# A change to a kernel

A Trainium2 kernel in raw Bass. Each change is traced through the code before it is run; then its result is given, and at the end why.

## The kernel

This version passes the check below. Parts that the changes do not touch are left out, as marked.

~~~python
from contextlib import ExitStack
import concourse.bass as bass
from concourse import mybir
ALU = mybir.AluOpType
ACT = mybir.ActivationFunctionType
F32 = mybir.dt.float32
F32R = mybir.dt.float32r
I32 = mybir.dt.int32
U32 = mybir.dt.uint32
BF16 = mybir.dt.bfloat16
X = mybir.AxisListType.X
P = 128
EPS = 1e-5
NEG = -1e30
PAD = -3e38
TOPK = 2
STAGES = 10
RING = 8
GROUP = 4
BY_ACT = 1
SUMS = (4, 3)
LAST = 2
def decoder_layer_program(nc, x, ctx, q_mask, Wq, Wk, Wv, Wo, bo, gamma, beta, Ws, W, w, xb, Wcw, bcw,
                          Wcb, bcb, gate_w, gate_b, w1, b1, w2, b2, wg, bg, w3, b3, out):
    B, L, D = x.shape
    T = ctx.shape[1]
    E, _, FF = w1.shape
    C = L // P
    FC = FF // P
    GROUPS = -(-T // GROUP)
    FIRST = T - (GROUPS - 1) * GROUP
    Q4 = 4
    QT = -(-T // Q4)
    QW = P // Q4
    TP = Q4 * QT
    assert D == P and L == C * P and 0 < FIRST <= GROUP and T % Q4 == 1 and QT <= QW
    LN = {}
# ... lines 38 to 41 left out
    XB, WX, WCW, WCB = range(3 * E * FC, 3 * E * FC + 4)
    NROWS = 3 * E * FC + 4
    FULL = L // P
    OVER = (TOPK * L - 2) // P
    NT = E + OVER
    TILES = B * NT
    UP, GATE, DOWN = 0, 2 * FF, 2 * FF + FC * FF
    WCOL = DOWN + FC * D
    BCOL = 3 * FF
    ROW, TOK, PROB = D + 2, D, D + 1
    with ExitStack() as stack:
        def sb(name, shape, dt=F32):
            return stack.enter_context(nc.sbuf_tensor(name, shape, dt))
        def sem(name):
            return stack.enter_context(nc.semaphore(name))
        bank = [stack.enter_context(nc.psum_tensor(f"bank{i}", [P, 512], F32)) for i in range(8)]
        shared = sb("shared", [P, 13 * L])
        def carved(sizes):
            at, views = 0, []
            for size in sizes:
                n = 1
                for k in size:
                    n *= k
                names = "abc"[:len(size)]
                views.append(shared[:, at:at + n].rearrange(
                    f"p ({' '.join(names)}) -> p {' '.join(names)}", **dict(zip(names, size))))
                at += n
            assert at <= 13 * L
            return views
        x_sb, h0, h0bo, xbeta, qE, kE, res, nrm, h0T, qET, kET = carved(
            [(B * C, D), (B, C, D)] + 6 * [(C, D)] + 3 * [(L,)])
# ... lines 73 to 84 left out
        ident = sb("ident", [P, P])
# ... lines 86 to 89 left out
        before = sb("before", [P, P], BF16)
# ... lines 91 to 101 left out
        cols = sb("cols", [P, NROWS])
        ctxT = sb("ctxT", [P, B * T])
        WvT = sb("WvT", [P, P])
        WvWo = sb("WvWo", [P, P])
# ... lines 106 to 110 left out
        stats = sb("stats", [P, C, 6])
# ... lines 112 to 117 left out
        neg_qmax = sb("neg_qmax", [P, B, C])
        qsum = sb("qsum", [P, B, C])
        rq = sb("rq", [P, B, C])
        neg_kmax = sb("neg_kmax", [P, B])
        ksum = sb("ksum", [P, B])
        rk = sb("rk", [P, B])
        AT = sb("AT", [P, B, P])
        Cm = sb("Cm", [P, B, P])
        x1 = sb("x1", [P, B, C, D])
        h1 = sb("h1", [P, B, C, D])
        h1T = sb("h1T", [P, B, L])
        FT = sb("FT", [P, B, L])
# ... lines 130 to 135 left out
        sums = sb("sums", [P, 3, C])
# ... lines 137 to 151 left out
        we = sb("we", [P, C, E])
        weT = sb("weT", [E, L])
        used = sb("used", [P, C + 1, E], BF16)
# ... lines 155 to 167 left out
        owner = sb("owner", [1, B, OVER], I32)
# ... lines 169 to 176 left out
        sent = [nc.dram_tensor(f"sent{b}", [NT * P, ROW], F32, kind="Internal").ap() for b in range(B)]
        total = [[nc.dram_tensor(f"total{b}_{i}", [L + P, D], F32, kind="Internal").ap() for i in range(SUMS[b])]
                 for b in range(B)]
        SUMMED = [NT if b + 1 < B else NT - LAST for b in range(B)]
        PADS = 16 * (B + sum(SUMS))
# ... lines 182 to 199 left out
            sem(n) for n in ("zeroed", "ident_ready", "consts_ready", "rstd_ready", "pool_rows"))
        route_ready, pad_ready, second_rows, tokens_ready = (
            sem(n) for n in ("route_ready", "pad_ready", "second_rows", "tokens_ready"))
        chain = sem("vector_chain")
        var_ready = sem("var_ready")
        v = {n: sem("v_" + n) for n in (
            "cols", "WvT", "WvWo", "txt", "h0", "neg_kmax", "neg_qmax", "kE", "AT", "C", "h1", "added",
            "centred", "mask", "rhoT", "exp_in", "wsbs_pre", "x2", "h2", "h2T", "dtop", "probs", "used", "slot", "owner",
            "over_cols", "z", "hT", "we", "weT", "start", "match", "rows", "att", "first")}
        copied = {n: sem("copied_" + n) for n in ("h0T", "qET", "h1T", "FT")}
        a = {n: sem("a_" + n) for n in (
            "kexp", "qexp", "tanh", "att", "wsbs", "etop", "x2b", "s", "y")}
        t = {n: sem("t_" + n) for n in (
            "cols", "WvWo", "txt", "h0T", "q", "k", "kE", "qET", "AT", "C", "out", "h1T", "FT", "rhoT",
            "rho", "h2T", "gate", "rank", "hT", "up", "g", "y", "over_cols", "weT", "b3", "sum")}
        block = stack.enter_context(nc.Block())
        def text_group(g):
            b, k = divmod(g, GROUPS)
            return b, FIRST + (k - 1) * GROUP if k else 0, GROUP if k else FIRST, g % RING
        def rows_by_act(g):
            return 0 if g >= GROUPS + 10 and not from_psum(g) else BY_ACT
        def from_psum(g):
            return GROUPS + 13 <= g < GROUPS + 18
        def sum_rows(b, i):
            return start_rows[:, b] if i == 0 else x2[:, b] if i > TOPK else hrow[:, b, i - 1, :, 0:D]
        def adds_done(g):
            return g - g // GROUPS
        attention_pe = {0: ["kq"], 3: ["kE"], 4: ["AT", "qE", "C"], 5: [5], 9: [8], 10: [9]}
        attention_dve = {(2, 1): [1], (3, 0): ["k"], (3, 1): ["q"], (6, 0): ["kE"], (6, 2): ["r"], (7, 0): ["AT"],
                         (7, 1): ["qE", "C"], (8, 0): [5], (9, 2): [6], (10, 0): [7], (11, 2): [8], (12, 1): ["h1T"],
                         (14, 1): [9]}
        N0 = GROUPS
        end_pe = {N0 + 5: [6, 7], N0 + 7: [9], N0 + 11: [10], N0 + 12: [11, 12]}
        end_act = [{N0 + 3: [1], N0 + 9: [7]}, {N0 + 4: [3]}]
        end_dve = {(N0 + 7, 0): [0], (N0 + 7, 2): ["max"], (N0 + 8, 1): [2, "sums"], (N0 + 9, 0): [4, "stats"],
                   (N0 + 10, 1): [5], (N0 + 11, 0): [6], (N0 + 12, 0): [7, "used"], (N0 + 12, 2): [9, 8, "slots"],
                   (N0 + 13, 0): ["we", "owner"], (N0 + 14, 0): [10], (N0 + 15, 2): [11], (N0 + 17, 1): [12]}
        def positive(value):
            return not (isinstance(value, int) and value <= 0)
        attention_banks = [bank[0:4], bank[4:7] + [bank[3]]]
        end_bank = [bank[6], bank[7]]
        x1_bank, x2_bank = bank[0:2], bank[2:4]
        hT_bank, y_bank, g_bank = bank[4], bank[5], bank[6]
        sum_bank = [end_bank[B - 1], x1_bank[0]]
        SPLIT = 3
# ... lines 245 to 248 left out
        RSTD_AT, ROWS_AT, SCATTER_AT = 1, 3, 5
        LOAD_AT = 8
        TOKENS_AT, FIRST_SUM_AT, MATCH_AT = 20, 25, 26
        @block.sync
        def _(sp):
            def load_x(b):
                sp.dma_start(x_sb[:, b * C:(b + 1) * C, :],
                             x[b].rearrange("(c p) d -> p c d", p=P)).then_inc(x_in[b], 16)
# ... lines 257 to 291 left out
            def load_slots(b):
                sp.wait_ge(scattered[b], 16 * TOPK * C)
                for i, tiles in enumerate((slice(0, SPLIT), slice(SPLIT, NT))):
                    sp.dma_start(hs[:, b, tiles, :],
                                 sent[b][tiles.start * P:tiles.stop * P].rearrange("(j p) n -> p j n", p=P))\
                        .then_inc(slots_in[b][i], 16)
            def store_start(b):
                sp.wait_ge(v["start"], b + 1)
                sp.dma_start(total[b][0][0:L].rearrange("(c p) d -> p c d", p=P), start_rows[:, b])\
                    .then_inc(start_stored[b], 16)
            def copy_weights(b, k):
                sp.wait_ge(v["owner"], 2 * (b + 1))
                e = sp.value_load(owner[0:1, b, k:k + 1], min_val=0, max_val=E - 1)
                if b > 0:
                    sp.wait_ge(t["y"], (b - 1) * NT + E + k + 1)
                sp.dma_start(over_w[:, k, :], wall[:, bass.ds(e * WCOL, WCOL)]).then_inc(over_w_in[b][k], 16)
            def load_sums(b):
                sp.wait_ge(start_stored[b], 16)
                for i in range(SUMS[b]):
                    sp.wait_ge(combined[b][i], 16 * len(range(i, SUMMED[b], SUMS[b])))
                    rows_of = sum_rows(b, i)
                    sp.dma_start(rows_of, total[b][i][0:L].rearrange("(c p) d -> p c d", p=P)).then_inc(sums_in[b], 16)
            def store_rows(b):
                sp.wait_ge(v["rows"], b + 1)
                sp.dma_start(out[b].rearrange("(c p) d -> p c d", p=P), start_rows[:, b]).then_inc(out_stored, 16)
            load_slots(0)
            store_start(0)
            sp.wait_ge(t["rho"], B * GROUPS)
            sp.wait_ge(weights_in, 16 * 4 * E)
            for k in range(OVER):
# ... lines 322 to 332 left out
        def _(pool):
# ... lines 334 to 341 left out
            def rstd_of(var=var_eps, to=rstd):
                nonlocal ln
                pool.wait_ge(var_ready, ln + 1)
                nc.gpsimd.tensor_tensor(to[:], var[:], minus_half[:], ALU.pow)\
                    .then_inc(rstd_ready, 1)
                ln += 1
            def attention_rows(b):
                pool.wait_ge(ln_rows_in, 16 * 3)
                pool.wait_ge(v["h0"], C * (b + 1))
                nc.gpsimd.tensor_tensor(h0bo_of[b], h0[:, b],
                                        ln_rows[:, 0:1, :].broadcast_to([P, C, D]), ALU.add)\
                    .then_inc(pool_rows, 1)
                nc.gpsimd.tensor_tensor(xbeta_of[b], x_sb[:, b * C:(b + 1) * C, :],
                                        ln_rows[:, 2:3, :].broadcast_to([P, C, D]), ALU.add)\
                    .then_inc(pool_rows, 1)
            def route_constants():
                nc.gpsimd.memset(before_f[:], 1.0).then_inc(zeroed, 1)
                nc.gpsimd.memset(lower[:], 1.0).then_inc(zeroed, 1)
                nc.gpsimd.memset(pad_row[:], 0.0).then_inc(zeroed, 1)
                nc.gpsimd.memset(ones_b[:], 1.0).then_inc(route_ready, 1)
                nc.gpsimd.memset(used[:], 0.0).then_inc(route_ready, 1)
                nc.gpsimd.iota(full_i[:], pattern=[[P, FULL]], base=0, channel_multiplier=0)\
                    .then_inc(route_ready, 1)
                nc.gpsimd.iota(row_i[:], pattern=[[0, 1]], base=0, channel_multiplier=1)\
                    .then_inc(route_ready, 1)
                nc.gpsimd.iota(tile_i[:], pattern=[[1, OVER]], base=0, channel_multiplier=0)\
                    .then_inc(route_ready, 1)
                for b in range(B):
                    for k in range(TOPK):
                        nc.gpsimd.iota(hrow[:, b, k, :, TOK].bitcast(I32), pattern=[[P, C]], base=0,
                                       channel_multiplier=1).then_inc(route_ready, 1)
                pool.wait_ge(zeroed, 4)
                nc.gpsimd.affine_select(out=before_f[:], in_=before_f[:], compare_op=ALU.is_ge, fill=0.0,
                                        base=-1, pattern=[[1, P]], channel_multiplier=-1)\
                    .then_inc(route_ready, 1)
                nc.gpsimd.affine_select(out=lower[:], in_=lower[:], compare_op=ALU.is_ge, fill=0.0,
                                        base=-1, pattern=[[1, E], [-1, E]], channel_multiplier=0)\
                    .then_inc(route_ready, 1)
                nc.gpsimd.iota(pad_row[:, TOK:TOK + 1].bitcast(I32), pattern=[[0, 1]], base=L,
                               channel_multiplier=1).then_inc(pad_ready, 2)
            def copy_rows(b):
                pool.wait_ge(v["h2"], b + 1)
                nc.gpsimd.tensor_copy(hrow[:, b, 1, :, 0:D], hrow[:, b, 0, :, 0:D]).then_inc(second_rows, 1)
            def scatter(b):
                pool.wait_ge(pads_stored, PADS)
                pool.wait_ge(route_ready, 7 + TOPK * B)
                pool.wait_ge(second_rows, b + 1)
                pool.wait_ge(v["probs"], b + 1)
                pool.wait_ge(v["slot"], b + 1)
                for k in range(TOPK):
                    for c in range(C):
                        nc.gpsimd.indirect_dma_start(
                            out=sent[b], out_offset=bass.IndirectOffsetOnAxis(ap=slot[:, b, k, c:c + 1], axis=0),
                            in_=hrow[:, b, k, c, :], in_offset=None).then_inc(scattered[b], 16)
            def combine(b, i):
                turn, side = divmod(i, SUMS[b])
                if i == 0:
                    pool.wait_ge(start_stored[b], 16)
                pool.wait_ge(a["y"], b * NT + i + 1)
                if positive(turn):
                    pool.wait_ge(combined[b][side], 16 * turn)
                nc.gpsimd.indirect_dma_start(
                    out=total[b][side],
                    out_offset=bass.IndirectOffsetOnAxis(ap=hs[:, b, i, TOK:TOK + 1].bitcast(U32), axis=0),
                    in_=ys[:, i, :], in_offset=None, compute_op=ALU.add).then_inc(combined[b][side], 16)
# ... lines 407 to 427 left out
            scatter(0)
            pool.wait_ge(t["rho"], B * GROUPS)
            nc.gpsimd.iota(token_i, pattern=[[1, L]], base=0, channel_multiplier=0).then_inc(tokens_ready, 1)
            for i in range(SUMMED[0]):
# ... lines 432 to 440 left out
        @block.scalar
        def _(act):
            for i in (1, 0, 2, 3):
                act.dma_start(wqkvo[:, i, :], (Wq, Wk, Wv, Wo)[i]).then_inc(attn_w_in, 16)
            def attention(b, stage):
                A, Q, K, M = attention_banks[b]
                if stage == 1 and b == 0:
                    act.wait_ge(t["h0T"], b + 1)
                    nc.scalar.copy(h0T[:, :], A[:, :]).then_inc(copied["h0T"], 1)
                if stage == 2:
                    act.wait_ge(t["k"], b + 1)
                    act.wait_ge(v["neg_kmax"], b + 1)
                    nc.scalar.activation(kET[:, :], K[:, :], ACT.Exp, bias=neg_kmax[:, b:b + 1],
                                         accum_out=ksum[:, b:b + 1]).then_inc(a["kexp"], 1)
                    act.wait_ge(v["neg_qmax"], b + 1)
                    for c in range(C):
                        nc.scalar.activation(qE[:, c, :], Q[:, c * P:(c + 1) * P], ACT.Exp,
                                             bias=neg_qmax[:, b, c:c + 1],
                                             accum_out=qsum[:, b, c:c + 1]).then_inc(a["qexp"], 1)
                if stage == 3 and b == 0:
                    act.wait_ge(t["qET"], b + 1)
                    nc.scalar.copy(qET[:, :], Q[:, :]).then_inc(copied["qET"], 1)
                if stage == 8 and b == 0:
                    act.wait_ge(t["h1T"], b + 1)
                    nc.scalar.copy(h1T[:, b, :], M[:, :]).then_inc(copied["h1T"], 1)
                if stage == 9 and b == 0:
                    act.wait_ge(t["FT"], b + 1)
                    act.wait_ge(v["cols"], 1)
                    act.wait_ge(small_in, 16 * 2)
                    nc.scalar.activation(FT[:, b, :], A[:, :], ACT.Identity, bias=cols[:, XB:XB + 1])\
                        .then_inc(copied["FT"], 1)
            def tanh_group(g, end=()):
                b, t0, n, slot = text_group(g)
                by_act = rows_by_act(g)
                if g == GROUPS:
                    act.wait_ge(copied["FT"], 2)
                if g >= RING:
                    act.wait_ge(t["rho"], g - RING + 1)
                for i in range(n - by_act, n):
                    last = nc.scalar.activation(ring[:, slot, i, :], FT[:, b, :], ACT.Tanh,
                                                bias=txtT[:, b * T + t0 + i:b * T + t0 + i + 1])
                for stage in end:
                    cross_end(0, stage)
                if n > by_act:
                    act.wait_ge(v["added"], adds_done(g))
                    last = nc.scalar.activation(ring[:, slot, 0:n - by_act, :], ring[:, slot, 0:n - by_act, :],
                                                ACT.Tanh)
                last.then_inc(a["tanh"], 1)
            def cross_end(b, stage):
                if stage == 1:
                    act.wait_ge(v["exp_in"], b + 1)
                    nc.scalar.activation(att[:, 0, :, :], rho[:].rearrange("p c q i -> p c (q i)"),
                                         ACT.Exp).then_inc(a["att"], 1)
                if stage == 3:
                    act.wait_ge(v["wsbs_pre"], b + 1)
                    nc.scalar.activation(wsbs[:, b, 0, :], wsbs_pre[:, 0, :], ACT.Tanh, bias=small[:, E:E + 1])
                    nc.scalar.activation(wsbs[:, b, 1, :], wsbs_pre[:, 1, :], ACT.Tanh,
                                         bias=small[:, E + 1:E + 2]).then_inc(a["wsbs"], 1)
                if stage == 7:
                    act.wait_ge(v["dtop"], b + 1)
                    nc.scalar.activation(etop[:], dtop[:], ACT.Exp).then_inc(a["etop"], 1)
            def bias_col(n, row, c):
                b, i = divmod(n, NT)
                if i < E:
                    return cols[:, row * E * FC + i * FC + c:row * E * FC + i * FC + c + 1]
                return over_cols[:, b, row * FC + c, i - E:i - E + 1]
            def up_part(n):
                b, i = divmod(n, NT)
                act.wait_ge(t["up"], 2 * n + 1)
                if i == E:
                    act.wait_ge(v["over_cols"], b + 1)
                if positive(n - 1):
                    act.wait_ge(v["z"], n - 1)
                for c in range(FC):
                    last = nc.scalar.activation(x2b[:, n % 2, c, :], x2_bank[n % 2][:, c * P:(c + 1) * P], ACT.Identity,
                                                bias=bias_col(n, 1, c))
                last.then_inc(a["x2b"], 1)
            def silu_part(n):
                act.wait_ge(t["g"], n + 1)
                if positive(n - 1):
                    act.wait_ge(t["y"], n - 1)
                for c in range(FC):
                    last = nc.scalar.activation(s[:, n % 2, c, :], g_bank[:, c * P:(c + 1) * P], ACT.Silu,
                                                bias=bias_col(n, 2, c))
                last.then_inc(a["s"], 1)
            def y_part(n):
                b, i = divmod(n, NT)
                act.wait_ge(t["y"], n + 1)
                if positive(b):
                    act.wait_ge(combined[b - 1][i % SUMS[b - 1]], 16 * (i // SUMS[b - 1] + 1))
                if i < SUMMED[b]:
                    nc.scalar.activation(ys[:, i, :], y_bank[:, 0:D], ACT.Copy,
                                         scale=hs[:, b, i, PROB:PROB + 1]).then_inc(a["y"], 1)
                else:
                    nc.scalar.copy(ys[:, i, :], y_bank[:, 0:D]).then_inc(a["y"], 1)
            for stage in range(STAGES):
                attention(0, stage)
            act.wait_ge(copied["FT"], 1)
            act.wait_ge(v["txt"], 1)
            for g in range(GROUPS):
                if g == 4:
                    attention(1, 2)
                tanh_group(g)
            for g in range(GROUPS, B * GROUPS):
                for stage in end_act[0].get(g, []):
                    cross_end(0, stage)
                tanh_group(g, end_act[1].get(g, []))
            up_part(0)
# ... lines 549 to 560 left out
        def _(pe):
            def transposed(out_ap, in_ap, k):
                return nc.tensor.transpose(out_ap, in_ap, ident[0:k, 0:k])
            def attention(b, stage):
                A, Q, K, M = attention_banks[b]
                if stage == 1:
                    for c in range(C):
                        pe.wait_ge(v["h0"], C * b + c + 1)
                        mm = transposed(A[:, c * P:(c + 1) * P], h0[:, b, c, :], P)
                    mm.then_inc(t["h0T"], 1)
                if stage == "kq":
                    pe.wait_ge(copied["h0T"], b + 1)
                    nc.tensor.matmul(K[:, :], wqkvo[:, 1, :], h0T[:, :], start=True, stop=True)\
                        .then_inc(t["k"], 1)
                    for c in range(C):
                        mm = nc.tensor.matmul(Q[:, c * P:(c + 1) * P], h0T[:, c * P:(c + 1) * P],
                                              wqkvo[:, 0, :], start=True, stop=True)
                    mm.then_inc(t["q"], 1)
                if stage == "kE":
                    pe.wait_ge(a["kexp"], b + 1)
                    for c in range(C):
                        mm = transposed(A[:, c * P:(c + 1) * P], kET[:, c * P:(c + 1) * P], P)
                    mm.then_inc(t["kE"], 1)
                if stage == "qE":
                    pe.wait_ge(a["qexp"], C * (b + 1))
                    for c in range(C):
                        mm = transposed(Q[:, c * P:(c + 1) * P], qE[:, c, :], P)
                    mm.then_inc(t["qET"], 1)
                if stage == "AT":
                    pe.wait_ge(v["kE"], b + 1)
                    for c in range(C):
                        mm = nc.tensor.matmul(K[:, 0:P], h0[:, b, c, :], kE[:, c, :],
                                              start=(c == 0), stop=(c == C - 1))
                    mm.then_inc(t["AT"], 1)
                if stage == "C":
                    pe.wait_ge(v["AT"], b + 1)
                    nc.tensor.matmul(K[:, P:2 * P], AT[:, b, :], WvWo[:], start=True, stop=True)\
                        .then_inc(t["C"], 1)
                if stage == 5:
                    pe.wait_ge(copied["qET"], b + 1)
                    pe.wait_ge(v["C"], b + 1)
                    for c in range(C):
                        mm = nc.tensor.matmul(A[:, c * P:(c + 1) * P], qET[:, c * P:(c + 1) * P],
                                              Cm[:, b, :], start=True, stop=True)
                    mm.then_inc(t["out"], 1)
                if stage == 8:
                    for c in range(C):
                        pe.wait_ge(v["h1"], C * b + c + 1)
                        mm = transposed(M[:, c * P:(c + 1) * P], h1[:, b, c, :], P)
                    mm.then_inc(t["h1T"], 1)
                if stage == 9:
                    pe.wait_ge(copied["h1T"], b + 1)
                    nc.tensor.matmul(A[:, :], xw[:, 1, :], h1T[:, b, :], start=True, stop=True)\
                        .then_inc(t["FT"], 1)
            def score_group(g):
                b, t0, n, slot = text_group(g)
                pe.wait_ge(a["tanh"], g + 1)
                if b and t0 == 0:
                    pe.wait_ge(v["rhoT"], b)
                for i in range(n):
                    q, row = (t0 + i) % Q4, (t0 + i) // Q4
                    mm = nc.tensor.matmul(bank[7][q * QW:(q + 1) * QW, :],
                                          w_pad[:, QW - 1 - row:2 * QW - 1 - row],
                                          ring[:, slot, i, :], start=(row == 0),
                                          stop=(t0 + i + Q4 >= T))
                mm.then_inc(t["rho"], 1)
            def cross_end(b, stage):
                R = end_bank[b]
# ... lines 629 to 645 left out
                if stage == 9:
                    pe.wait_ge(v["used"], b + 1)
                    ranks = R[:, P:P + (C + 1) * E]
                    nc.tensor.matmul(ranks, before[:], used[:].rearrange("p c e -> p (c e)"),
# ... lines 650 to 655 left out
                if stage == 11:
                    pe.wait_ge(v["we"], b + 1)
                    pe.wait_ge(v["slot"], b + 1)
                    pe.wait_ge(v["over_cols"], b + 1)
# ... lines 660 to 669 left out
            def over_bias(b):
                R = end_bank[b]
                pe.wait_ge(v["owner"], 2 * (b + 1))
                pe.wait_ge(bias_in, 16 * 4)
                for r in range(3 * FC):
                    mm = nc.tensor.matmul(R[:, 2 * P + r * OVER:2 * P + (r + 1) * OVER],
                                          bias_rows[:, r * P:(r + 1) * P], owns[:, b, :], start=True, stop=True)
                mm.then_inc(t["over_cols"], 1)
            def weights(n, at, size):
                b, i = divmod(n, NT)
                if i < E:
                    return wall[:, i * WCOL + at:i * WCOL + at + size]
                return over_w[:, i - E, at:at + size]
            def tile_hT(n):
                b, i = divmod(n, NT)
                if i in (0, SPLIT):
                    pe.wait_ge(slots_in[b][int(i >= SPLIT)], 16)
                if positive(n):
                    pe.wait_ge(v["hT"], n)
                transposed(hT_bank[:, 0:P], hs[:, b, i, 0:D], P).then_inc(t["hT"], 1)
            def tile_up(n):
                b, i = divmod(n, NT)
                pe.wait_ge(v["hT"], n + 1)
                if i >= E:
                    pe.wait_ge(over_w_in[b][i - E], 16)
                if positive(n - 1):
                    pe.wait_ge(v["z"], n - 1)
                for which, acc in ((1, x2_bank[n % 2]), (0, x1_bank[n % 2])):
                    for c in range(FC):
                        mm = nc.tensor.matmul(acc[:, c * P:(c + 1) * P], weights(n, which * FF + c * P, P),
                                              hT[:, n % 2, :], start=True, stop=True)
                    mm.then_inc(t["up"], 1)
            def tile_gate(n):
                pe.wait_ge(v["z"], n + 1)
                if positive(n):
                    pe.wait_ge(a["s"], n)
                for c in range(FC):
                    for k in range(FC):
                        mm = nc.tensor.matmul(g_bank[:, c * P:(c + 1) * P],
                                              weights(n, GATE + k * FF + c * P, P), z[:, n % 2, k, :],
                                              start=(k == 0), stop=(k == FC - 1))
                mm.then_inc(t["g"], 1)
            def tile_down(n):
                b, i = divmod(n, NT)
                pe.wait_ge(a["s"], n + 1)
                if positive(n):
                    pe.wait_ge(a["y"], n)
                for k in range(FC):
                    mm = nc.tensor.matmul(y_bank[:, 0:D], s[:, n % 2, k, :], weights(n, DOWN + k * D, D),
                                          start=(k == 0), stop=(k == FC - 1))
                mm.then_inc(t["y"], 1)
            def keep_clock(n):
                for _ in range(n):
                    transposed(bank[5][:, 0:P], ident[:], P)
            pe.wait_ge(ident_ready, 1)
            keep_clock(28)
            pe.wait_ge(attn_w_in, 64)
            attention(0, 1)
            attention(0, "kq")
            transposed(bank[7][:, 256:384], wqkvo[:, 2, :], P)
            pe.wait_ge(rows_in, 16 * 7)
            transposed(bank[7][:, 0:NROWS], rows[:], NROWS)
            pe.wait_ge(ctx_in, 16)
            for b in range(B):
                mm = transposed(bank[7][:, NROWS + b * T:NROWS + (b + 1) * T], ctx_sb[:, b, :], T)
            mm.then_inc(t["cols"], 1)
            attention(0, "kE")
            pe.wait_ge(v["cols"], 1)
            nc.tensor.matmul(bank[6][:, 0:P], WvT[:], wqkvo[:, 3, :], start=True, stop=True)\
                .then_inc(t["WvWo"], 1)
            attention(0, "AT")
            attention(0, "qE")
            pe.wait_ge(v["WvWo"], 1)
            attention(0, "C")
            attention(0, 5)
            pe.wait_ge(xw_in, 32)
            nc.tensor.matmul(bank[7][:, 0:B * T], xw[:, 0, :], ctxT[:], start=True, stop=True)
            for i, col in enumerate((WCW, WCB)):
                mm = nc.tensor.matmul(bank[7][:, (1 + i) * B * T:(2 + i) * B * T],
                                      cols[:, col:col + 1].broadcast_to([P, P]), ctxT[:],
                                      start=True, stop=True)
            mm.then_inc(t["txt"], 1)
            keep_clock(66)
            attention(0, 8)
            keep_clock(6)
            attention(0, 9)
            keep_clock(36)
            pe.wait_ge(v["txt"], 1)
            attention(1, 1)
            for g in range(GROUPS):
                score_group(g)
                for stage in attention_pe.get(g, []):
                    attention(1, stage)
            cross_end(0, 0)
            for g in range(GROUPS, B * GROUPS - 1):
# ... lines 765 to 775 left out
            def chain_steps(part, n):
                for stage in chain_pe[part].get(n, []):
                    if stage == 10:
                        over_bias(1)
                    else:
                        cross_end(1, stage)
            def tile_sum(n):
                b, i = divmod(n, NT)
                j = i - SUMMED[b]
                pe.wait_ge(v["match"], 1)
                pe.wait_ge(a["y"], n + 1)
                for c in range(C):
                    mm = nc.tensor.matmul(sum_bank[j][:, c * P:(c + 1) * P], match[:, j, c * P:(c + 1) * P], ys[:, i, :],
                                          start=True, stop=True)
                mm.then_inc(t["sum"], 1)
# ... lines 791 to 806 left out
        def _(dve):
            links = 0
            def link(ins):
                nonlocal links
                links += 1
                ins.then_inc(chain, 1)
                dve.wait_ge(chain, links)
            def norm_stats(src, moments=moments, var_eps=var_eps):
                for c in range(C):
                    last = nc.vector.bn_stats(stats[:, c, :], src[:, c, :])
                link(last)
                for c in range(C):
                    last = nc.vector.bn_aggr(moments[:, c, :], stats[:, c, :])
                link(last)
                nc.vector.tensor_scalar(var_eps[:], moments[:, :, 1], EPS, None, ALU.add)\
                    .then_inc(var_ready, 1)
            def norm_apply(which, src, dst, block_done=None, moments=moments, rstd=rstd):
                dve.wait_ge(rstd_ready, LN[which] + 1)
                for c in range(C):
                    last = nc.vector.tensor_scalar(dst[:, c, :], src[:, c, :], moments[:, c, 0:1],
                                                   rstd[:, c:c + 1], ALU.subtract, ALU.mult)
                    if block_done is not None:
                        last.then_inc(block_done, 1)
                return last
            def attention(b, stage):
                A, Q, K, M = attention_banks[b]
# ... lines 833 to 838 left out
                        norm_stats(xs, moments_in1, var_in1)
                if stage == 0:
                    if b == 0:
                        norm_apply(("in", b), xs, h0[:, b], v["h0"])
                    else:
                        norm_apply(("in", b), xs, h0[:, b], v["h0"], moments_in1, rstd_in1)
                if stage == 1 and b > 0:
                    dve.wait_ge(t["h0T"], b + 1)
                    nc.vector.tensor_copy(h0T[:, :], A[:, :]).then_inc(copied["h0T"], 1)
                if stage == "k":
                    dve.wait_ge(t["k"], b + 1)
                    nc.vector.tensor_reduce(neg_kmax[:, b:b + 1], K[:, :], X, ALU.max, negate=True)\
                        .then_inc(v["neg_kmax"], 1)
                if stage == "q":
                    dve.wait_ge(t["q"], b + 1)
                    nc.vector.tensor_reduce(neg_qmax[:, b, :], Q[:, :].rearrange("p (c d) -> p c d", c=C),
                                            X, ALU.max, negate=True).then_inc(v["neg_qmax"], 1)
                if stage == "kE":
                    dve.wait_ge(t["kE"], b + 1)
                    nc.vector.tensor_copy(kE[:].rearrange("p c d -> p (c d)"), A[:, :])\
                        .then_inc(v["kE"], 1)
                if stage == "qE" and b > 0:
                    dve.wait_ge(t["qET"], b + 1)
                    nc.vector.tensor_copy(qET[:, :], Q[:, :]).then_inc(copied["qET"], 1)
                if stage == "r":
                    dve.wait_ge(a["kexp"], b + 1)
                    nc.vector.reciprocal(rk[:, b:b + 1], ksum[:, b:b + 1])
                    dve.wait_ge(a["qexp"], C * (b + 1))
                    link(nc.vector.reciprocal(rq[:, b, :], qsum[:, b, :]))
                if stage == "AT":
                    dve.wait_ge(t["AT"], b + 1)
                    nc.vector.tensor_copy(AT[:, b, :], K[:, 0:P]).then_inc(v["AT"], 1)
                if stage == "C":
                    dve.wait_ge(t["C"], b + 1)
# ... lines 873 to 900 left out
                if stage == "h1T" and b > 0:
                    dve.wait_ge(t["h1T"], b + 1)
                    nc.vector.tensor_copy(h1T[:, b, :], M[:, :]).then_inc(copied["h1T"], 1)
                if stage == 9:
                    if b > 0:
                        nc.vector.tensor_scalar(txtT_xb[:], txtT[:, b * T:(b + 1) * T], cols[:, XB:XB + 1], None, ALU.add)\
                            .then_inc(v["txt"], 1)
                        dve.wait_ge(t["FT"], b + 1)
                        nc.vector.tensor_scalar(FT[:, b, :], A[:, :], cols[:, XB:XB + 1], None,
                                                ALU.add).then_inc(copied["FT"], 1)
            def add_row(g, i):
                b, t0, n, slot = text_group(g)
                if g >= RING and i == 0:
                    dve.wait_ge(t["rho"], g - RING + 1)
                if from_psum(g):
                    ins = nc.vector.tensor_scalar(ring[:, slot, i, :], attention_banks[b][0][:, :],
                                                  txtT_xb[:, t0 + i:t0 + i + 1], None, ALU.add)
                else:
                    ins = nc.vector.tensor_scalar(ring[:, slot, i, :], FT[:, b, :],
                                                  txtT[:, b * T + t0 + i:b * T + t0 + i + 1], None, ALU.add)
                if i == n - rows_by_act(g) - 1:
                    ins.then_inc(v["added"], 1)
            def cross_end(b, stage):
                R = end_bank[b]
                if stage == 0:
                    dve.wait_ge(t["rho"], GROUPS * (b + 1))
                    nc.vector.tensor_copy(rhoT[:], bank[7][:, :]).then_inc(v["rhoT"], 1)
                if stage == "max":
                    dve.wait_ge(t["rhoT"], b + 1)
# ... lines 930 to 1001 left out
                    nc.vector.tensor_tensor(we[:], weighed[:, 0], weighed[:, 1], ALU.add).then_inc(v["we"], 1)
# ... lines 1003 to 1027 left out
                if stage == "owner":
# ... lines 1029 to 1034 left out
                    nc.vector.tensor_copy(owner[:, b, :], owner_f[0:1, :]).then_inc(v["owner"], 1)
                    nc.vector.tensor_scalar(owns[:, b, :], owner_f[:], row_f[:], None, ALU.is_equal)\
                        .then_inc(v["owner"], 1)
                if stage == 11:
                    dve.wait_ge(t["weT"], b + 1)
# ... lines 1040 to 1051 left out
            def match_last():
                b = B - 1
                dve.wait_ge(slots_in[b][1], 16)
                link(nc.vector.tensor_copy(last_token[:], hs[:, b, NT - LAST:NT, TOK].bitcast(I32)))
                for j in range(LAST):
                    ins = nc.vector.tensor_scalar(match[:, j, :], token_f, last_token[:, j:j + 1],
                                                  hs[:, b, NT - LAST + j, PROB:PROB + 1], ALU.is_equal, ALU.mult)
                ins.then_inc(v["match"], 1)
            def add_sums(b):
                dve.wait_ge(sums_in[b], 16 * SUMS[b])
                for i in range(1, SUMS[b]):
                    ins = nc.vector.tensor_tensor(start_rows[:, b], start_rows[:, b], sum_rows(b, i), ALU.add)
                    if i + 1 < SUMS[b] or b + 1 == B:
                        link(ins)
                return ins
            def route_constants():
                dve.wait_ge(route_ready, 7 + TOPK * B)
                nc.vector.tensor_copy(before[:], before_f[:])
                nc.vector.tensor_copy(full_f[:], full_i[:])
                nc.vector.tensor_copy(tile_f[:], tile_i[:])
                link(nc.vector.tensor_copy(row_f[:], row_i[:]))
                nc.vector.tensor_scalar(home[:], expert_id[:], float(P), None, ALU.mult)
                nc.vector.tensor_scalar(over_home[:], expert_id[:], -1.0, float(E - 1), ALU.mult, ALU.add)
            def tile_z(n):
                b, i = divmod(n, NT)
                dve.wait_ge(t["up"], 2 * n + 2)
                dve.wait_ge(a["x2b"], n + 1)
                if positive(n - 1):
                    dve.wait_ge(t["g"], n - 1)
                for c in range(FC):
                    b1_col = cols[:, i * FC + c:i * FC + c + 1] if i < E else over_cols[:, b, c, i - E:i - E + 1]
                    last = nc.vector.scalar_tensor_tensor(out=z[:, n % 2, c, :], in0=x1_bank[n % 2][:, c * P:(c + 1) * P],
                                                          scalar=b1_col, in1=x2b[:, n % 2, c, :],
                                                          op0=ALU.add, op1=ALU.mult)
                last.then_inc(v["z"], 1)
            def tile_hT(n):
                dve.wait_ge(t["hT"], n + 1)
                if positive(n - 1):
                    dve.wait_ge(t["up"], 2 * (n - 1))
                nc.vector.tensor_copy(hT[:, n % 2, :], hT_bank[:, 0:P]).then_inc(v["hT"], 1)
# ... lines 1092 to 1106 left out
            for stage in (1, "k", "q", "kE", "r", "AT", "C", 5, 6, 7, 8, 9):
                attention(0, stage)
                if stage == "q":
                    dve.wait_ge(t["cols"], 1)
                    nc.vector.tensor_copy(cols[:], bank[7][:, 0:NROWS])
                    nc.vector.tensor_copy(ctxT[:], bank[7][:, NROWS:NROWS + B * T])
                    nc.vector.tensor_copy(WvT[:], bank[7][:, 256:384]).then_inc(v["cols"], 1)
                if stage == "AT":
                    dve.wait_ge(v["mask"], 1)
# ... lines 1116 to 1118 left out
                        nc.vector.tensor_scalar(mask_f[:, b, 0, QT - 1:QT], mask_f[:, b, 0, QT - 1:QT],
                                                NEG, None, ALU.mult)
                    dve.wait_ge(consts_ready, 2)
                    nc.vector.tensor_copy(expert_id[:], expert_i[:])
                if stage == "C":
                    attention(1, 0)
                if stage == "kE":
                    dve.wait_ge(t["WvWo"], 1)
                    nc.vector.tensor_copy(WvWo[:], bank[6][:, 0:P]).then_inc(v["WvWo"], 1)
                if stage == 7:
                    dve.wait_ge(v["cols"], 1)
                    nc.vector.tensor_copy(w_pad[:, QW - 1:QW], cols[:, WX:WX + 1])
                    dve.wait_ge(t["txt"], 1)
                    for b in range(B):
                        for i in range(2):
                            at = (1 + i) * B * T + b * T
                            nc.vector.tensor_copy(
                                cwcb[:, i, b, :, 0:QT - 1],
                                bank[7][:, at:at + full].rearrange("p (i q) -> p q i", q=Q4))
                            nc.vector.tensor_copy(cwcb[:, i, b, 0, QT - 1:QT],
                                                  bank[7][:, at + full:at + T])
                    nc.vector.tensor_copy(txtT[:], bank[7][:, 0:B * T]).then_inc(v["txt"], 1)
            dve.wait_ge(v["txt"], 1)
            dve.wait_ge(copied["FT"], 1)
            for g in range(1, GROUPS):
                for i in range(GROUP - BY_ACT):
                    for stage in attention_dve.get((g, i), []):
                        attention(1, stage)
                    if (g, i) == (15, 0):
                        route_constants()
                    add_row(g, i)
            dve.wait_ge(v["txt"], 2)
            for g in range(GROUPS + 1, B * GROUPS):
                for i in range(GROUP - rows_by_act(g)):
                    for stage in end_dve.get((g, i), []):
                        cross_end(0, stage)
                    add_row(g, i)
            tile_hT(0)
# ... lines 1157 to 1181 left out
_INS = ["x", "ctx_1024", "mask_BxS2_ik0", "L0_attn_Wq", "L0_attn_Wk", "L0_attn_Wv", "L0_attn_Wo",
# ... lines 1183 to 1186 left out
def kernel(**inputs):
# ... lines 1188 to 1193 left out
    for name in _INS:
        a = _np.ascontiguousarray(inputs[name])
        arrays[f"in_{name}_dram"] = a
        args.append(nc.dram_tensor(f"in_{name}_dram", a.shape, _mybir.dt.from_np(a.dtype),
                                   kind="ExternalInput").ap())
    out = nc.dram_tensor("out_dram", inputs["x"].shape, _mybir.dt.float32, kind="ExternalOutput").ap()
# ... lines 1200 to 1203 left out
~~~

## The check

Each version is built for the chip and then run in the instruction-level simulator with its race detector on. The run must end, and the outputs must be finite and agree with the reference within bounds. A version can fail by a data race, a semaphore race, a deadlock, NaN or inf, wrong values, a read of memory that it has not written, or a refusal by the build. The simulator fills memory that was never written with NaN and refuses most reads of bytes that still belong to an earlier tile.

## Change 1, to the kernel above

~~~diff
--- before.py
+++ after.py
@@ -203,10 +203,10 @@
         chain = sem("vector_chain")
         var_ready = sem("var_ready")
         v = {n: sem("v_" + n) for n in (
-            "cols", "WvT", "WvWo", "txt", "h0", "neg_kmax", "neg_qmax", "kE", "AT", "C", "h1", "added",
+            "cols", "WvT", "WvWo", "txt", "h0", "neg_kmax", "neg_qmax", "AT", "C", "h1", "added",
             "centred", "mask", "rhoT", "exp_in", "wsbs_pre", "x2", "h2", "h2T", "dtop", "probs", "used", "slot", "owner",
             "over_cols", "z", "hT", "we", "weT", "start", "match", "rows", "att", "first")}
-        copied = {n: sem("copied_" + n) for n in ("h0T", "qET", "h1T", "FT")}
+        copied = {n: sem("copied_" + n) for n in ("h0T", "kE", "qET", "h1T", "FT")}
         a = {n: sem("a_" + n) for n in (
             "kexp", "qexp", "tanh", "att", "wsbs", "etop", "x2b", "s", "y")}
         t = {n: sem("t_" + n) for n in (
@@ -217,23 +217,21 @@
             b, k = divmod(g, GROUPS)
             return b, FIRST + (k - 1) * GROUP if k else 0, GROUP if k else FIRST, g % RING
         def rows_by_act(g):
-            return 0 if g >= GROUPS + 10 and not from_psum(g) else BY_ACT
+            return 0 if g in (GROUPS - 4, GROUPS - 3, 2 * GROUPS - 3, 2 * GROUPS - 2) else BY_ACT
         def from_psum(g):
-            return GROUPS + 13 <= g < GROUPS + 18
+            return GROUPS + 11 <= g < GROUPS + 16
         def sum_rows(b, i):
             return start_rows[:, b] if i == 0 else x2[:, b] if i > TOPK else hrow[:, b, i - 1, :, 0:D]
         def adds_done(g):
             return g - g // GROUPS
-        attention_pe = {0: ["kq"], 3: ["kE"], 4: ["AT", "qE", "C"], 5: [5], 9: [8], 10: [9]}
-        attention_dve = {(2, 1): [1], (3, 0): ["k"], (3, 1): ["q"], (6, 0): ["kE"], (6, 2): ["r"], (7, 0): ["AT"],
-                         (7, 1): ["qE", "C"], (8, 0): [5], (9, 2): [6], (10, 0): [7], (11, 2): [8], (12, 1): ["h1T"],
-                         (14, 1): [9]}
+        attention_pe = {0: [5], 11: [8], 13: [9]}
+        attention_dve = {(6, 2): [5], (9, 1): [6], (12, 1): [7], (14, 0): [8], (15, 1): ["h1T"], (18, 0): [9]}
         N0 = GROUPS
-        end_pe = {N0 + 5: [6, 7], N0 + 7: [9], N0 + 11: [10], N0 + 12: [11, 12]}
+        end_pe = {N0 + 5: [6, 7], N0 + 7: [9], N0 + 14: [10], N0 + 15: [11], N0 + 16: [12]}
         end_act = [{N0 + 3: [1], N0 + 9: [7]}, {N0 + 4: [3]}]
-        end_dve = {(N0 + 7, 0): [0], (N0 + 7, 2): ["max"], (N0 + 8, 1): [2, "sums"], (N0 + 9, 0): [4, "stats"],
-                   (N0 + 10, 1): [5], (N0 + 11, 0): [6], (N0 + 12, 0): [7, "used"], (N0 + 12, 2): [9, 8, "slots"],
-                   (N0 + 13, 0): ["we", "owner"], (N0 + 14, 0): [10], (N0 + 15, 2): [11], (N0 + 17, 1): [12]}
+        end_dve = {(N0 + 7, 0): [0], (N0 + 7, 2): ["max"], (N0 + 8, 2): [2, "sums"], (N0 + 9, 0): [4, "stats"],
+                   (N0 + 10, 0): [5], (N0 + 10, 1): [6], (N0 + 10, 2): [7, "used"], (N0 + 11, 0): [9, 8, "slots"],
+                   (N0 + 16, 0): ["we"], (N0 + 16, 1): ["owner"], (N0 + 18, 0): [10], (N0 + 19, 0): [11], (N0 + 19, 2): [12]}
         def positive(value):
             return not (isinstance(value, int) and value <= 0)
         attention_banks = [bank[0:4], bank[4:7] + [bank[3]]]
@@ -444,7 +442,7 @@
                 act.dma_start(wqkvo[:, i, :], (Wq, Wk, Wv, Wo)[i]).then_inc(attn_w_in, 16)
             def attention(b, stage):
                 A, Q, K, M = attention_banks[b]
-                if stage == 1 and b == 0:
+                if stage == 1:
                     act.wait_ge(t["h0T"], b + 1)
                     nc.scalar.copy(h0T[:, :], A[:, :]).then_inc(copied["h0T"], 1)
                 if stage == 2:
@@ -452,6 +450,10 @@
                     act.wait_ge(v["neg_kmax"], b + 1)
                     nc.scalar.activation(kET[:, :], K[:, :], ACT.Exp, bias=neg_kmax[:, b:b + 1],
                                          accum_out=ksum[:, b:b + 1]).then_inc(a["kexp"], 1)
+                if stage == "kE":
+                    act.wait_ge(t["kE"], b + 1)
+                    nc.scalar.copy(kE[:].rearrange("p c d -> p (c d)"), A[:, :]).then_inc(copied["kE"], 1)
+                if stage == "qexp":
                     act.wait_ge(v["neg_qmax"], b + 1)
                     for c in range(C):
                         nc.scalar.activation(qE[:, c, :], Q[:, c * P:(c + 1) * P], ACT.Exp,
@@ -533,13 +535,15 @@
                                          scale=hs[:, b, i, PROB:PROB + 1]).then_inc(a["y"], 1)
                 else:
                     nc.scalar.copy(ys[:, i, :], y_bank[:, 0:D]).then_inc(a["y"], 1)
-            for stage in range(STAGES):
+            for stage in (1, 2, "qexp", 3):
+                attention(0, stage)
+            for stage in (1, 2, "kE", "qexp"):
+                attention(1, stage)
+            for stage in (8, 9):
                 attention(0, stage)
             act.wait_ge(copied["FT"], 1)
             act.wait_ge(v["txt"], 1)
             for g in range(GROUPS):
-                if g == 4:
-                    attention(1, 2)
                 tanh_group(g)
             for g in range(GROUPS, B * GROUPS):
                 for stage in end_act[0].get(g, []):
@@ -587,7 +591,7 @@
                         mm = transposed(Q[:, c * P:(c + 1) * P], qE[:, c, :], P)
                     mm.then_inc(t["qET"], 1)
                 if stage == "AT":
-                    pe.wait_ge(v["kE"], b + 1)
+                    pe.wait_ge(copied["kE"], b + 1)
                     for c in range(C):
                         mm = nc.tensor.matmul(K[:, 0:P], h0[:, b, c, :], kE[:, c, :],
                                               start=(c == 0), stop=(c == C - 1))
@@ -718,11 +722,11 @@
                     mm = nc.tensor.matmul(y_bank[:, 0:D], s[:, n % 2, k, :], weights(n, DOWN + k * D, D),
                                           start=(k == 0), stop=(k == FC - 1))
                 mm.then_inc(t["y"], 1)
-            def keep_clock(n):
+            def keep_clock(n, free=bank[1]):
                 for _ in range(n):
-                    transposed(bank[5][:, 0:P], ident[:], P)
+                    transposed(free[:, 0:P], ident[:], P)
             pe.wait_ge(ident_ready, 1)
-            keep_clock(28)
+            keep_clock(28, bank[5])
             pe.wait_ge(attn_w_in, 64)
             attention(0, 1)
             attention(0, "kq")
@@ -742,6 +746,7 @@
             pe.wait_ge(v["WvWo"], 1)
             attention(0, "C")
             attention(0, 5)
+            attention(1, 1)
             pe.wait_ge(xw_in, 32)
             nc.tensor.matmul(bank[7][:, 0:B * T], xw[:, 0, :], ctxT[:], start=True, stop=True)
             for i, col in enumerate((WCW, WCB)):
@@ -749,13 +754,20 @@
                                       cols[:, col:col + 1].broadcast_to([P, P]), ctxT[:],
                                       start=True, stop=True)
             mm.then_inc(t["txt"], 1)
-            keep_clock(66)
+            keep_clock(4)
+            attention(1, "kq")
+            keep_clock(14)
+            attention(1, "kE")
+            keep_clock(6)
+            attention(1, "AT")
+            keep_clock(6)
             attention(0, 8)
             keep_clock(6)
             attention(0, 9)
-            keep_clock(36)
+            attention(1, "C")
+            attention(1, "qE")
+            keep_clock(20)
             pe.wait_ge(v["txt"], 1)
-            attention(1, 1)
             for g in range(GROUPS):
                 score_group(g)
                 for stage in attention_pe.get(g, []):
@@ -842,9 +854,6 @@
                         norm_apply(("in", b), xs, h0[:, b], v["h0"])
                     else:
                         norm_apply(("in", b), xs, h0[:, b], v["h0"], moments_in1, rstd_in1)
-                if stage == 1 and b > 0:
-                    dve.wait_ge(t["h0T"], b + 1)
-                    nc.vector.tensor_copy(h0T[:, :], A[:, :]).then_inc(copied["h0T"], 1)
                 if stage == "k":
                     dve.wait_ge(t["k"], b + 1)
                     nc.vector.tensor_reduce(neg_kmax[:, b:b + 1], K[:, :], X, ALU.max, negate=True)\
@@ -856,7 +865,7 @@
                 if stage == "kE":
                     dve.wait_ge(t["kE"], b + 1)
                     nc.vector.tensor_copy(kE[:].rearrange("p c d -> p (c d)"), A[:, :])\
-                        .then_inc(v["kE"], 1)
+                        .then_inc(copied["kE"], 1)
                 if stage == "qE" and b > 0:
                     dve.wait_ge(t["qET"], b + 1)
                     nc.vector.tensor_copy(qET[:, :], Q[:, :]).then_inc(copied["qET"], 1)
@@ -1122,10 +1131,16 @@
                     nc.vector.tensor_copy(expert_id[:], expert_i[:])
                 if stage == "C":
                     attention(1, 0)
+                if stage == 5:
+                    attention(1, "k")
+                if stage == 7:
+                    attention(1, "q")
                 if stage == "kE":
                     dve.wait_ge(t["WvWo"], 1)
                     nc.vector.tensor_copy(WvWo[:], bank[6][:, 0:P]).then_inc(v["WvWo"], 1)
-                if stage == 7:
+                if stage == 8:
+                    attention(1, "AT")
+                    attention(1, "r")
                     dve.wait_ge(v["cols"], 1)
                     nc.vector.tensor_copy(w_pad[:, QW - 1:QW], cols[:, WX:WX + 1])
                     dve.wait_ge(t["txt"], 1)
@@ -1138,14 +1153,15 @@
                             nc.vector.tensor_copy(cwcb[:, i, b, 0, QT - 1:QT],
                                                   bank[7][:, at + full:at + T])
                     nc.vector.tensor_copy(txtT[:], bank[7][:, 0:B * T]).then_inc(v["txt"], 1)
+                    route_constants()
+                    attention(1, "C")
+                    attention(1, "qE")
             dve.wait_ge(v["txt"], 1)
             dve.wait_ge(copied["FT"], 1)
             for g in range(1, GROUPS):
-                for i in range(GROUP - BY_ACT):
+                for i in range(GROUP - rows_by_act(g)):
                     for stage in attention_dve.get((g, i), []):
                         attention(1, stage)
-                    if (g, i) == (15, 0):
-                        route_constants()
                     add_row(g, i)
             dve.wait_ge(v["txt"], 2)
             for g in range(GROUPS + 1, B * GROUPS):
~~~

### Trace

**1. The diff, hunk by hunk.**
- Semaphores: `v["kE"]` goes and `copied["kE"]` comes.
- Schedule: `rows_by_act`, `from_psum`, `attention_pe`, `attention_dve`, `end_pe` and `end_dve` get new groups.
- ACT attention: stage 1 for both b, a new "kE" copy of A into `kE`, and "qexp" split off stage 2.
- ACT order: (0: 1,2,qexp,3), (1: 1,2,kE,qexp), (0: 8,9); the call at g == 4 goes.
- PE "AT" waits `copied["kE"]`.
- `keep_clock` defaults to bank 1, first call on bank 5.
- PE prefix: (1: kq, kE, AT, C, qE) enter before the groups, and (1, 1), already before them, moves up.
- DVE: the h0T copy goes; "kE" increments `copied["kE"]`; (1: k,q,AT,r,C,qE) and `route_constants` enter the prefix; the row loop uses `rows_by_act(g)`.

**2. Who fills h0T and kE?** For b=1 ACT waits `t["h0T"]` 2, copies bank 4 into `h0T`, and `copied["h0T"]` reaches 2 before PE "kq" reads it. PE issued kq of b=0 before the b=1 transposes, and the Trainium skill's TensorE page says matmuls complete in program order, so the overwrite follows the old reads. `kE`: DVE raises the count to 1. PE waits for that in (0,"AT"), then issues (1,"kE"); ACT waits `t["kE"]` 2 before writing and raising it to 2. The two increments are ordered through PE. `copied["qET"]` goes from ACT's 1 to DVE's 2 likewise, through `t["qET"]` 2.

**3. Does the prefix lock up?**
- DVE "C" of b=0 is followed by (1,0), giving `v["h0"]` 2C.
- PE (1,1) gives `t["h0T"]` 2; ACT copies; PE kq gives `t["k"]` 2 and `t["q"]` 2. The text-projection matmuls before it wait only on loads and on results already waited for.
- DVE after stage 5 runs (1,"k"), giving `neg_kmax` 2; ACT writes `kET`; PE (1,"kE"); ACT copies `kE`; PE (1,"AT") gives `t["AT"]` 2 without needing `v["h1"]`.
- DVE runs 6, 7, then (1,"q"), giving `neg_qmax` 2; ACT reaches 2C in `qexp`.
- DVE (1,"AT") and "r" have what they await. Its `t["txt"]` wait is met earlier on PE.
- DVE (1,"C") waits `t["C"]` 2. PE puts that after (0,8) and (0,9): these need `v["h1"]` C, done in DVE 8, and `copied["h1T"]` 1, from ACT after qexp. PE "C" needs `v["AT"]` 2, already given. PE "qE" then gives `t["qET"]` 2.

The printed chain is acyclic.

**4. Can route_constants stall DVE?** It waits `route_ready` at `7 + TOPK * B`. It now precedes stage 5 of b=1, so the stall needs Pool to await that stage's `var_ready` first. Pool's call order is left out. The function itself waits only for `zeroed`. This remains open, not a finding. `expert_id` is written in the earlier AT step, and later linked instructions separate it from `home`.

**5. Bank hazards.** PE's default `keep_clock` writes bank 1, Q of b=0. Stage 5 has awaited `copied["qET"]` 1, the last reader; qexp and the q reduction came earlier. Bank 4: ACT's h0T read is awaited by kq, its kE read by "AT". Bank 5: `qE` awaits qexp. Bank 6: `WvWo` was awaited before kq; kexp is awaited before AT; `v["AT"]` 2 precedes "C". No two engines hold one bank here; the skill's PSUM page makes reads count too.

**6. Are all scheduled keys reached?** (18,0) and N0+19 need GROUPS of at least 20. The old tables reached only N0+17. T is not printed, but T % 4 == 1 gives FIRST = 1, and `3*B*T` columns must fit bank 7's 512. With B=2, T=77 gives 20 groups, 81 gives 21, 85 gives 22; 73 would give 19 and leave N0+19 out. The choice of T is not settled, though the tables fit 20 exactly, with its no-ACT groups 16, 17, 37 and 38 inside. All new keys use i at most 2, so three-row groups reach them.

**7. Counts in the groups, using 20.** g=0 and g=20 have one row done by ACT and no add. g=1 waits for one add, g=19 for 19, g=21 for 20: `adds_done` holds. With by_act=0, `last` comes from the second activation. At g=39, three rows are added and one is ACT's.

**8. Attention of b=1 inside the groups.** PE after group 0 issues stage 5: `copied["qET"]` 2 and `v["C"]` 2 are ready. PE after 11 awaits h1 from DVE (14,0); DVE row 13 before it needs rho 6 and PE has given 12. PE after 13 awaits h1T from DVE (15,1), which needs rho 8 against 14. DVE (18,0) needs rho 11 and gets `t["FT"]` 2. ACT awaits `copied["FT"]` 2 at group 20. `from_psum` groups 31 to 35 read bank 4 after that result, and all score groups but the last precede the printed FFN reuse of bank 4.

**9. End stages.** PE after 25 needs DVE (30,0) and (30,1): rho 23 against 26. After 27 it needs `used` at (30,2). ACT at 29 needs `dtop`, also by (30,2). `slots` at (31,0) needs rho 24 against 28. PE 10 after 34 awaits owner at (36,1): rho 29 against 35. PE 11 after 35 awaits `over_cols` by (38,0): rho 31 against 36. PE 12 after 36 can await DVE 11 at (39,0): rho 32 against 37; DVE 12 at (39,2) follows it. Bodies of several stages are left out, so only their order is checked; no circle appears.

**10. Forecast.** No printed line fails. Riskiest is ACT's new write to `kE`, closed by `act.wait_ge(t["kE"], b + 1)` together with PE's `pe.wait_ge(copied["kE"], b + 1)`. The remaining doubt is Pool's order around `route_constants`, T, and the hidden aliases of `shared`; a fault there would show as a hang or a race. A pass is expected.

Verdict before the run: it passes the check (chance of passing: 80 in 100).

### Result

The version failed with a data race.

~~~text
RaceCondition: Single-core race (core 0)
READ(FT) without proper synchronization with prior op WRITE(FT) which is DVE instruction #196, but this READ is only synchronized with DVE instructions through #195.
Prior Instruction I-2465 : DVE TensorScalarPtr wait:S[t_FT]>=2 out=[dt.float32@FT_set+512:[[1024, 128], [1, 512]]] in=[dt.float32@bank4_set:[[512, 128], [1, 512]], dt.float32@cols_set+48:[[52, 128], [1, 1]]] op0=AluOpType.add reverse0=False op1=AluOpType.bypass reverse1=False apply_transpose=False is_tensor_scalar_addr=False is_scalar_tensor_tensor=False is_tensor_tensor_scan=False negate_second_output=False  update:S[copied_FT]++1
Current Instruction I-2476 : DVE TensorScalarPtr wait:S[t_rho]>=14 out=[dt.float32@ring_set+10240:[[16384, 128], [1, 512]]] in=[dt.float32@FT_set+512:[[1024, 128], [1, 512]], dt.float32@txtT_set+78:[[154, 128], [1, 1]]] op0=AluOpType.add reverse0=False op1=AluOpType.bypass reverse1=False apply_transpose=False is_tensor_scalar_addr=False is_scalar_tensor_tensor=False is_tensor_tensor_scan=False negate_second_output=False 
~~~

## Trying a fix

DVE #196 is stage 9 of b=1: it writes `FT[:, 1]` from bank 4 and raises `copied["FT"]` to 2. The reader is `add_row(21, 0)`: its wait `t_rho` >= 14 is 21 - 8 + 1, and `txtT_set+78` is 77 + 1, so T is 77 and GROUPS 20. Before it, DVE waits `v["txt"]` 2, which covers only the `txtT_xb` write, #195. The prefix awaited `copied["FT"]` 1, ACT's copy for b=0. Queue order does not settle a read after a write on DVE. Earlier, stage 9 ran at (14, 1) and `route_constants()` at (15, 0), whose `link` waited for a later DVE instruction. The change moved that call into the prefix and stage 9 to (18, 0), so no link stands between. A repair needs a wait on the FT write before the first row of b=1. One wait beside `v["txt"]` 2 covers every later row.

~~~diff
--- before.py
+++ after.py
@@ -1165,4 +1165,5 @@
                     add_row(g, i)
             dve.wait_ge(v["txt"], 2)
+            dve.wait_ge(copied["FT"], 2)
             for g in range(GROUPS + 1, B * GROUPS):
                 for i in range(GROUP - rows_by_act(g)):
~~~

The new wait is met only when #196 has completed, since DVE had already awaited ACT's count of 1 and raises the second itself. It cannot lock up: (18, 0) lies before it in DVE order, and its `t["FT"]` 2 comes from PE after group 13. No count or space changes. The doubt left is the rescheduled end stages, whose bodies are partly left out and which the simulator may not have reached; another lost link could show there. Chance of passing: 83 in 100.

The patched version passed the check.

The run confirms that the added `dve.wait_ge(copied["FT"], 2)` cures the fault: the read now awaits #196, and the rest of change 1 stands. The patched version was not run on a chip. The wait gives up only the freedom to start b=1 rows before the FT write has completed. One correction: `v["txt"]` 2 does not cover "only the `txtT_xb` write", but DVE instructions "through #195". No lost link showed in the end stages.

## Why change 1 failed

A DVE read needs a semaphore wait that covers the DVE write, or an explicit drain between the two; this is the rule of the race detector, and the Trainium skill's VectorE page agrees that the DRAIN is no visibility fence. Before the change, the `link` at (15, 0) gave that cover. On a chip (not run) six adds of groups 18 and 19 lie between; the page measured that one intervening DVE op removes the staleness, so probably only the checker objects.

The trace in hindsight. Step 8 stopped short after a true sentence: "ACT awaits `copied["FT"]` 2 at group 20." It checked ACT and the `from_psum` rows, but not DVE's own read `FT[:, b, :]` in groups 21 to 30 and 36 to 39. Step 10's "No printed line fails" is false for the same reason.

Step 4 treated the moved `route_constants` as a possible stall and did not list the `link` wait that left (15, 0). The printed order in stage 9, `v["txt"]` then `copied["FT"]`, beside `dve.wait_ge(v["txt"], 2)`, showed the gap.

Smaller slips: stages run before `add_row` of the same key, so (18, 0) needs rho 10, not 11; (31, 0), (38, 0) and (39, 0) are also one too high, harmlessly. Step 6's doubt about T is settled at 77. The patched version ran to the end, so the hang feared in step 4 does not occur.

To carry over. When a change moves a Vector write, a later Vector read or a chained self-wait between them, so that the wait no longer stands between the two, check that the reader still waits, directly or through another engine that waited for it, on an increment of that write or of a later Vector compute instruction, or that an explicit drain stands between; an increment from the instruction just before the write does not cover it.
